# A change to a kernel

A Trainium2 kernel in raw Bass. Each change is traced through the code before it is run; then its result is given, and at the end why.

## The inputs

From the reference program:

~~~python
kernel_name = 'mk_hybrid_d1_jaxref_r8_1c411d'
~~~

The reference program's inputs, by name, type and shape:

~~~text
L0_attn_a_x: float32 [16, 256, 128]
L0_attn_a_W_q: float32 [128, 128]
L0_attn_a_W_k: float32 [128, 128]
L0_attn_a_W_v: float32 [128, 128]
L0_attn_b_qkv_w: float32 [384, 128]
L0_attn_b_qkv_b: float32 [384]
L0_attn_b_out_w: float32 [128, 128]
L0_attn_b_out_b: float32 [128]
L0_ffn_gate_w: float32 [128, 8]
L0_ffn_gate_b: float32 [8]
L0_ffn_sh_w1: float32 [128, 512]
L0_ffn_sh_b1: float32 [512]
L0_ffn_sh_w2: float32 [512, 128]
L0_ffn_sh_b2: float32 [128]
L0_ffn_ew1: float32 [8, 128, 512]
L0_ffn_eb1: float32 [8, 512]
L0_ffn_ew2: float32 [8, 512, 128]
L0_ffn_eb2: float32 [8, 128]
~~~

## The kernel

This version passes the check below. Parts that the changes do not touch are left out, as marked.

~~~python
from contextlib import ExitStack
import concourse.bass as bass
from concourse import mybir
F32 = mybir.dt.float32
F16 = mybir.dt.float16
I32 = mybir.dt.int32
ALU = mybir.AluOpType
ACT = mybir.ActivationFunctionType
AX_X = mybir.AxisListType.X
ds = bass.ds
def build(nc, x, W_q, W_k, W_v, qkv_w, qkv_b, out_w, out_b, gate_w, gate_b, sh_w1, sh_b1, sh_w2,
          sh_b2, ew1, eb1, ew2, eb2, out):
    NBATCH, SEQ, D = x.shape
    P = 128
    T = NBATCH * SEQ // P
    CB = SEQ // P
    E, _, I = ew1.shape
    NE = E + 1
    CH = I // P
    TOPK = 2
    BT = 2
    BR = BT * P
    NBLK = (TOPK * T * P + E * (BR - 1)) // BR
# ... lines 24 to 34 left out
    NG = 4
    GT, GB = T // NG, NBATCH // NG
    PARTS = ((0, 2 * GT), (2 * GT, GT), (3 * GT, GT))
    STORES = ((0, 4), (4, 4), (8, 4), (12, 2), (14, 2))
    NEXT = ((0, 2), (2, 2), (4, 4), (8, 8), (16, 8), (24, 8))
    NHEAD, HD = 16, D // 16
    HG = NHEAD // 4
    assert (D, CB, HD) == (128, 2, 8) and REST == 3 and NS % 4 == 0 and GB == 4
    XS = 8.0
    WS = 64.0
    PS = XS * WS
# ... lines 46 to 58 left out
    with ctx:
        def sb(name, shape, dt):
            return ctx.enter_context(nc.sbuf_tensor(name, shape, dt))
        def sem(name):
            return ctx.enter_context(nc.semaphore(name))
        xres = sb("xres", [P, T, D], F32)
        xn = sb("xn", [P, T, D], F32)
        hl = sb("hl", [P, T, RW], F16)
        xT = sb("xT", [P, T, 2 * P], F16)
        w1s = sb("w1s", [P, NE, 2, I], F16)
        w2s = sb("w2s", [P, E, 2, CH * D], F16)
        w2f = sb("w2f", [P, CH * D], F32)
        bt = sb("bt", [P, BN], F16)
# ... lines 72 to 78 stand in the diff
        ident16 = sb("ident16", [P, P], F16)
        ident32 = sb("ident32", [P, P], F32)
        upper16 = sb("upper16", [P, P], F16)
# ... lines 82 to 88 stand in the diff
        ids_c = sb("ids_c", [P, T], F32)
# ... lines 90 to 95 left out
        msum = sb("msum", [P, 3, E], F16)
# ... lines 97 to 102 stand in the diff
        stats = sb("stats", [P, T, 6], F32)
        mean = sb("mean", [P, T], F32)
        var = sb("var", [P, T], F32)
        gap = sb("gap", [P, T], F32)
        rstd = sb("rstd", [P, T], F32)
# ... lines 108 to 119 stand in the diff
        xg = sb("xg", [P, 4, 2 * BR], F16)
        yst = sb("yst", [P, 4, BT, D], F32)
        gy = sb("gy", [P, 4, 4, D], F32)
# ... lines 123 to 151 left out
        ps = ctx.enter_context(nc.psum_tensor("ps", [P, 8, 512], F32))
# ... lines 153 to 179 left out
        vx = sb("vx", [P, 2, CB, NHEAD, 32], F32)
# ... lines 181 to 187 left out
        attn = h32[:, 1, 0:CB * D].rearrange("p (c d) -> p c d", c=CB)
# ... lines 189 to 198 stand in the diff
        wdiag = hl[:, :, :].rearrange("p t n -> p (t n)").bitcast(F32)[:, 0:T * D].rearrange(
            "p (k t d) -> p k t d", k=TOPK, t=T // 2)
        xnb = yst[:, :, :, :].rearrange("p u t d -> p (u t) d")
        wstage = h32[:, :, :].rearrange("p u (w n) -> p u w n", w=2)
        wnat = part(20 * D, 7 * D).rearrange("p (i d) -> p i d", d=D)
        b1nat = part(27 * D, D)[0:NE * CH, :]
        gstage = part(28 * D, E)
        xd = x.rearrange("b (p c) d -> p b (c d)", p=P)
        od = out.rearrange("b (p c) d -> p b (c d)", p=P)
        xrows = xres[:, :, :].rearrange("p (b c) d -> p b (c d)", c=CB)
        BIASES, col = [], 0
        for at, n, b in ((B2, D, sh_b2), (BV, D, qkv_b[2 * D:3 * D]), (BO, D, out_b), (BQK, D, qkv_b[0:D]),
                         (BQK + D, D, qkv_b[D:2 * D]), (BG, E, gate_b)):
            rows = min(P, n)
            BIASES.append((at, n, rows, col, b.rearrange("(p c) -> p c", p=rows)))
# ... lines 214 to 219 stand in the diff
        bias_lo = sem("bias_lo")
        bias_rows = sem("bias_rows")
        ewt_in = [sem(f"ewt_in{u}") for u in range(2)]
# ... lines 223 to 228 stand in the diff
        gate_split = sem("gate_split")
# ... lines 230 to 233 left out
        class Ln:
            stats = sem("ln_stats")
            var = sem("ln_var")
# ... lines 237 to 258 left out
        class Post:
# ... lines 260 to 284 left out
            y_landed = [(s, 16 * TOPK) for s in y_in] + [
                (s, 16 * (len(range(v, NBLK, 4)) + TOPK)) for v, s in enumerate(load)]
# ... lines 287 to 297 stand in the diff
            done = sem("a_done")
        class Moe:
            def __init__(self, r):
# ... lines 301 to 322 left out
                self.turn = sem(f"m{r}_turn")
                self.xg = sem(f"m{r}_xg")
                self.y_out = [sem(f"m{r}_y_out{u}") for u in range(4)]
                self.half = sem(f"m{r}_half")
# ... lines 327 to 336 stand in the diff
        class Att:
# ... lines 338 to 391 left out
        LAST = NBATCH - 1
# ... lines 393 to 425 left out
        def group(ap, g):
            return ap[:, ds(GT * g, GT), :]
        def next_group(ap, g):
            return ap[:, ds(*NEXT[g]), :]
        def batches(ap, g):
            return ap[:, ds(GB * g, GB), :]
        def laid_rows(par, r, last, at=0):
# ... lines 433 to 443 left out
        def two(ap, t):
# ... lines 445 to 454 stand in the diff
            sp.dma_start(b1nat[0:E * CH, :], eb1.rearrange("e (c p) -> (e c) p", p=P)).then_inc(wnat_in, 16)
            sp.dma_start(b1nat[E * CH:NE * CH, :], sh_b1.rearrange("(c p) -> c p", p=P)).then_inc(wnat_in, 16)
            for at, n, rows, c, b in BIASES:
                sp.dma_start(bnat[0:rows, c:c + n // rows], b).then_inc(bias_in, 16)
            sp.dma_start(b2s[:, :, :], eb2.unsqueeze(0).to_broadcast([P, E, D])).then_inc(b2_in, 16)
            def expert(e, u, w1, w2):
                sp.dma_start(wstage[:, u, 0, :], w1).then_inc(ewt_in[u], 16)
                sp.dma_start(wstage[:, u, 1, :].rearrange("p (c d) -> p c d", c=CH), w2).then_inc(ewt_in[u], 16)
            def one(w, e):
# ... lines 464 to 481 stand in the diff
                sp.dma_start(laid_rows(par, 3, [[1, 2 * SEQ]]), fixed[:, :]).then_inc(fixed_in, 16)
            def store_rows():
# ... lines 484 to 490 stand in the diff
                    sp.wait_ge(m.y, 2 + m.ahead + n + 1)
                    sp.dma_start(ys[:, ds(n, 1), :, :], yst[:, u:u + 1, :, :]).then_inc(m.y_out[u], 16)
# ... lines 493 to 579 left out
        def _(pool):
# ... lines 581 to 593 left out
# ... lines 594 to 600 stand in the diff
            pool.memset(fixed[:, 0:SEQ], 0.0)
# ... lines 602 to 608 stand in the diff
# ... lines 609 to 617 left out
            pool.memset(reset[:, :, 0:1], 0.0).then_inc(const_made, 1)
            pool.memset(bt[:, :], 0.0).then_inc(const_made, 1)
            pool.wait_ge(const_made, 1)
# ... lines 621 to 629 stand in the diff
                    pool.tensor_tensor(o, wstage[:, u, w, :], cWS[:, 0:1].to_broadcast([P, I]),
                                       ALU.mult).then_inc(pool_step, 1)
                for n, w, dst in ((1, 0, w1s), (2, 1, w2s))[:1 if shared else 2]:
                    pool.wait_ge(pool_step, before + n)
                    pool.tensor_copy(half(dst, e, 0), wstage[:, u, w:w + 1, :]).then_inc(pool_step, 1)
                pool.wait_ge(pool_step, before + (3 if shared else 4))
                last = pool.tensor_tensor(half(w1s, e, 1), wstage[:, u, 0:1, :], half(w1s, e, 0), ALU.subtract)
# ... lines 637 to 654 stand in the diff
                def fetch_rows(f):
                    if f >= 4:
                        pool.wait_ge(m.turn, f - 3)
# ... lines 658 to 738 left out
            def over(ap, axis, n):
                shape = list(ap.shape)
                shape.insert(axis, n)
                return ap.unsqueeze(axis).to_broadcast(shape)
# ... lines 743 to 833 left out
        def _(pe):
# ... lines 835 to 848 stand in the diff
                            last = pe.transpose(LB[u][:, o:o + P],
# ... lines 850 to 857 stand in the diff
                        hi, lo = xT[:, t, 0:P], xT[:, t, P:2 * P]
                        mm(o, hi, gws[:, 0, :], True, False)
                        mm(o, hi, gws[:, 1, :], False, False)
                        mm(o, lo, gws[:, 0, :], False, False)
                        last = mm(o, cXS[:, 0:P], bt[:, BG:BG + E], False, True)
                    return last
# ... lines 864 to 906 stand in the diff
                    for h in range(2):
                        at = c * 2 * P + h * P
# ... lines 909 to 933 left out
            def moe_blocks(r):
# ... lines 935 to 979 left out
                def number(g, u):
                    pe.wait_ge(m.onehot, g + 1)
                    pe.wait_ge(m.numbered, g + 1)
                    for c in range(4):
# ... lines 984 to 990 stand in the diff
                    else:
                        pe.wait_ge(Post.load[u], 16 * (i + 1))
                    for h in range(2):
                        for t in range(BT):
                            o = h * BR + t * P
                            f = slice(h * D, (h + 1) * D)
                            last = pe.transpose(TB[u % 2][:, o:o + P],
                                                grow[:, BT * u + t, f] if r == 0 else erow[:, u, t, f], ident16[:, :])
                    last.then_inc(m.turn, 1)
# ... lines 1000 to 1054 left out
                    up(m.ahead + n, u, e, xg[:, u, 0:BR], xg[:, u, BR:2 * BR])
# ... lines 1056 to 1061 stand in the diff
                up_routed(1, 1, es[1])
                for n in range(NBLK):
                    if n + 2 < NBLK:
                        up_routed(n + 2, (n + 2) % 4, es[(n + 2) % 8])
                    if n + 3 < NBLK:
                        turn(n + 3, (n + 3) % 4, (n + 3) // 4)
                        if (n + 3) % 4 == 0:
                            at = (n + 3) % 8
# ... lines 1070 to 1082 left out
                    last.then_inc(Post.weighed, 1)
# ... lines 1084 to 1089 stand in the diff
                        up_shared(n + 2)
# ... lines 1091 to 1118 left out
            def project(body, b):
                project_on(attn_fill(body, "QK"), b)
# ... lines 1121 to 1262 left out
            def attn_end(body, b):
                weigh(b, b % 2, 3, 0)
                weigh(b, b % 2, 3, 1)
                turn_back(body, b, 0)
# ... lines 1267 to 1276 stand in the diff
            attention(attn_start, attn_body, attn_end)
# ... lines 1278 to 1305 stand in the diff
                scaled_rows(3)
                for g in range(2, NG):
                    hi(g)
                    for b in range(GB * (g - 2), GB * (g - 1)):
                        copy_out(b)
# ... lines 1311 to 1334 stand in the diff
                act.activation(rstd[:, gs], var[:, gs], ACT.Sqrt, bias=epsx[:, 0:1], scale=1.0 / (D * XS * XS))\
                    .then_inc(Post.std, 1)
# ... lines 1337 to 1527 left out
            def attn_end(body, b):
                sums_out(b, 1)
                attn_hi(body)
# ... lines 1531 to 1547 stand in the diff
        @block.vector
        def _(dve):
            def over(ap, axis, n):
                shape = list(ap.shape)
                shape.insert(axis, n)
                return ap.unsqueeze(axis).to_broadcast(shape)
            def tile_stats(b):
# ... lines 1555 to 1587 stand in the diff
                    for t in range(GT * g, GT * (g + 1)):
                        last = dve.scalar_tensor_tensor(xn[:, t, :], xres[:, t, :], mean[:, t:t + 1],
                                                        rstd[:, t:t + 1].to_broadcast([P, D]),
# ... lines 1591 to 1664 stand in the diff
                    Route.steps += 1
                    ins.then_inc(Post.step, 1)
# ... lines 1667 to 1818 left out
            def moe_blocks(r):
# ... lines 1820 to 1889 left out
                def invert():
                    result_shared(2)
                    for g in range(T // 4):
                        onehot(g, g % 2)
                        if g % 2:
                            result_shared(3 + g // 2)
                    link(dve.tensor_tensor(bexp[:, :, :], over(e8[1][:, :], 1, NBLK), over(iota_f[:, 0:NBLK], 2, E),
                                           ALU.is_le))
                    link(dve.tensor_reduce(bexpf[:, :], bexp[:, :, :], AX_X, ALU.add))
                    link(dve.tensor_scalar(bexp_i[:, :], bexpf[:, :], float(E - 1), None, ALU.min))
                    dve.tensor_copy(slot_i[:, :, :], slot[:, :, :])
                    dve.wait_ge(m.index, T // 4 + 1)
                    dve.tensor_scalar(tok_i[:, :], IDX, float(MIDDLE), None, ALU.add).then_inc(m.tok, 1)
                    for n in range(7, m.ahead):
                        result_shared(n)
# ... lines 1905 to 2002 left out
                if r == 0:
# ... lines 2004 to 2009 stand in the diff
                    combine_gathered(0)
# ... lines 2011 to 2111 left out
            def moments(b):
                dve.wait_ge(Att.done, b + 1)
                tile_stats(b)
# ... lines 2115 to 2188 left out
            def attn_end(body, b):
                normalise(body, b, 0)
                normalise(body, b, 1)
# ... lines 2192 to 2210 stand in the diff
_INS = ['L0_attn_a_x', 'L0_attn_a_W_q', 'L0_attn_a_W_k', 'L0_attn_a_W_v', 'L0_attn_b_qkv_w', 'L0_attn_b_qkv_b',
# ... lines 2212 to 2228 left out
~~~

## The check

Each version is built for the chip and then run in the instruction-level simulator with its race detector on. The run must end, and the outputs must be finite and agree with the reference within bounds. A version can fail by a data race, a semaphore race, a deadlock, NaN or inf, wrong values, a read of memory that it has not written, or a refusal by the build. The simulator fills memory that was never written with NaN and refuses most reads of bytes that still belong to an earlier tile.

## Change 1, to the kernel above

~~~diff
--- before.py
+++ after.py
@@ -72,7 +72,8 @@
         b1T = sb("b1T", [P, NE * CH], F32)
         b2s = sb("b2s", [P, E, D], F32)
         gws = sb("gws", [P, 2, E], F16)
-        waT = sb("waT", [P, 2, 3 * D], F16)
+        wa32 = sb("wa32", [P, 3 * D], F32)
+        wsum = sb("wsum", [P, 3], F32)
         wbT = sb("wbT", [P, 2, 4 * D], F16)
         fixed = sb("fixed", [P, 2 * SEQ], F16)
         scratch = sb("scratch", [P, 4096], F32)
@@ -82,7 +83,6 @@
         ones16 = sb("ones16", [P, P], F16)
         cXS = sb("cXS", [P, SEQ], F16)
         zero16 = sb("zero16", [P, P], F16)
-        onesC = sb("onesC", [P, P], F32)
         iota_i = sb("iota_i", [P, P], I32)
         iota_f = sb("iota_f", [P, P], F32)
         iota16 = sb("iota16", [P, P], F16)
@@ -97,6 +97,7 @@
         pad = sb("pad", [P, RW], F16)
         eps = sb("eps", [P, 1], F32)
         epsx = sb("epsx", [P, 1], F32)
+        epsq = sb("epsq", [P, 1], F32)
         cWS = sb("cWS", [P, 1], F32)
         warm = sb("warm", [P, 1], F32)
         reset = sb("reset", [P, E, T], F32)
@@ -108,12 +109,15 @@
         shift = sb("shift", [P, T], F32)
         varx = sb("varx", [P, GT], F32)
         nhalf = sb("nhalf", [P, GT], F32)
-        least = sb("least", [P, 1], F32)
         bnat = sb("bnat", [P, 56], F32)
         bhi = sb("bhi", [P, 56], F16)
         blo = sb("blo", [P, 56], F16)
-        ssq = sb("ssq", [P, 2, CB, 2], F32)
-        rnorm = sb("rnorm", [P, 2, CB, 2], F32)
+        ssq = sb("ssq", [P, 2, 2 * CB, 2], F32)
+        rnorm = sb("rnorm", [P, 2, 2 * CB, 2], F32)
+        kscale = sb("kscale", [P, 2, 2 * CB], F32)
+        deviation = sb("deviation", [P, T], F32)
+        least = sb("least", [P, T], F32)
+        vscale = sb("vscale", [P, T], F32)
         h32 = sb("h32", [P, 2, CH * BR], F32)
         hhi = sb("hhi", [P, 2, CH * BR], F16)
         hlo = sb("hlo", [P, 2, CH * BR], F16)
@@ -189,10 +193,11 @@
         ahi, alo = xg[:, 0, 0:SEQ], xg[:, 1, 0:SEQ]
         def part(at, n, dt=F32):
             return scratch[:, at:at + n].bitcast(dt) if dt != F32 else scratch[:, at:at + n]
-        junk = part(0, 4 * D).rearrange("p (n d) -> p n d", n=4)
-        qvs = part(4 * D, 8 * D).rearrange("p (u c j d) -> p u c j d", u=2, c=CB, j=2)
-        kv = part(12 * D, 4 * D).rearrange("p (u c d) -> p u c d", u=2, c=CB)
-        qg = part(16 * D, 4 * D).rearrange("p (u c d) -> p u c d", u=2, c=CB)
+        junk = hlo[:, :, :].rearrange("p u n -> p (u n)").bitcast(F32).rearrange("p (n d) -> p n d", n=8)
+        qvs = gy[:, :, :, :].rearrange("p v (c j) d -> p v c j d", c=CB)
+        kv = part(4 * D, 8 * D).rearrange("p (v c d) -> p v c d", v=4, c=CB)
+        qg = part(12 * D, 8 * D).rearrange("p (v c d) -> p v c d", v=4, c=CB)
+        xT32 = xn
         grow = part(0, 8 * D, F16).rearrange("p (u n) -> p u n", u=8)
         ytok_of = [part(0, 4 * TOPK * GC * D).rearrange("p (v k c d) -> p v k c d", v=4, k=TOPK, c=GC),
                    xn[:, :, :].rearrange("p (v k c) d -> p v k c d", v=4, k=TOPK)]
@@ -214,6 +219,7 @@
             col += n // rows
         NBIAS = col
         x_in = [sem(f"x_in{g}") for g in range(NG)]
+        wa_in = sem("wa_in")
         wnat_in = sem("wnat_in")
         bias_in = sem("bias_in")
         bias_hi = sem("bias_hi")
@@ -223,6 +229,7 @@
         ewt_used = sem("ewt_used")
         const_made = sem("const_made")
         pool_step = sem("pool_step")
+        wa_made = sem("wa_made")
         wT_turned = sem("wT_turned")
         wT_hi = sem("wT_hi")
         wT_lo = sem("wT_lo")
@@ -287,11 +294,9 @@
             weighed = sem("p_weighed")
         class Mix:
             qkv = sem("a_qkv")
-            qv = sem("a_qv")
             ssq = sem("a_ssq")
             std = sem("a_std")
-            clamped = sem("a_clamped")
-            rnorm = sem("a_rnorm")
+            inverse = sem("a_inverse")
             kv = sem("a_kv")
             mean = sem("a_mean")
             qg = sem("a_qg")
@@ -327,10 +332,21 @@
                 self.last = sem(f"m{r}_last")
         VBATCH = (NBATCH - 7, NBATCH - 5, NBATCH - 3, NBATCH - 1)
         SBATCH = [b for b in range(NBATCH) if b not in VBATCH]
-        def copied(r, b):
+        def copied(b):
             if b in VBATCH:
-                return Ln.xTv, len(VBATCH) * r + VBATCH.index(b) + 1
-            return Ln.xT, len(SBATCH) * r + SBATCH.index(b) + 1
+                return Ln.xTv, VBATCH.index(b) + 1
+            return Ln.xT, NBATCH + SBATCH.index(b) + 1
+        def qkv_bank(b, c):
+            return ps[:, 2 * (b % 2) + c, :]
+        def qkv_banks(b):
+            return ps[:, 2 * (b % 2):2 * (b % 2) + 2, :]
+        def gate_bank(b):
+            return ps[:, 4 + b % 2, 0:D]
+        def turned_x(b):
+            return ps[:, 6 + b % 2, 0:2 * P]
+        WB = ps[:, 0, :]
+        B1 = ps[:, 1, 0:NE * CH]
+        wb32 = yst[:, 0:2, :, :].rearrange("p u t d -> p (u t d)")
         moe = [Moe(r) for r in range(2)]
         def landed(n):
             return moe[0].rows[n % 4], 16 * (BT * len(range(n % 4, NBLK, 4)) + n // 4 + 1)
@@ -445,10 +461,11 @@
             return ap[:, ds(2 * t, 2), :]
         @block.sync
         def _(sp):
-            for g in range(NG):
+            sp.dma_start(batches(xrows, 0), batches(xd, 0)).then_inc(x_in[0], 16)
+            for i, w in enumerate((W_q, W_k, W_v)):
+                sp.dma_start(wnat[:, i, :], w).then_inc(wa_in, 16)
+            for g in range(1, NG):
                 sp.dma_start(batches(xrows, g), batches(xd, g)).then_inc(x_in[g], 16)
-            for i, w in enumerate((W_q, W_k, W_v)):
-                sp.dma_start(wnat[:, i, :], w).then_inc(wnat_in, 16)
             sp.dma_start(wnat[:, 3:6, :], qkv_w.rearrange("(m p) d -> p m d", p=P)).then_inc(wnat_in, 16)
             sp.dma_start(wnat[:, 6, :], out_w).then_inc(wnat_in, 16)
             sp.dma_start(gstage, gate_w).then_inc(wnat_in, 16)
@@ -464,18 +481,18 @@
                 return w[ds(e, 1), :, :].rearrange("a p n -> (a p) n")
             def two_of(e):
                 return one(ew1, e), one(ew2, e).rearrange("(c p) d -> p c d", p=P)
-            for u in range(2):
-                expert(u, u, *two_of(u))
-            with sp.Fori(0, (E - 2) // 2) as i:
-                for u in range(2):
-                    sp.wait_ge(ewt_used, 2 * i + u + 1)
-                    expert(0, u, *two_of(2 * i + 2 + u))
+            expert(E, 0, sh_w1, sh_w2.rearrange("(c p) d -> p c d", p=P))
+            expert(0, 1, *two_of(0))
+            for e in range(1, E - 2):
+                sp.wait_ge(ewt_used, e)
+                expert(e, (e + 1) % 2, *two_of(e))
             sp.wait_ge(bias_lo, 1)
             for at, n, rows, c, b in BIASES:
                 for r, half in ((0, bhi), (1, blo)):
                     sp.dma_start(bt[r:r + 1, at:at + n], half[0:rows, c:c + n // rows]).then_inc(bias_rows, 16)
-            sp.wait_ge(ewt_used, E - 1)
-            expert(E, 0, sh_w1, sh_w2.rearrange("(c p) d -> p c d", p=P))
+            for e in range(E - 2, E):
+                sp.wait_ge(ewt_used, e)
+                expert(e, (e + 1) % 2, *two_of(e))
             sp.wait_ge(const_made, 2)
             sp.dma_start(block_rows(E * ER), pads()).then_inc(Post.padded, 16)
             for par in range(2):
@@ -484,7 +501,7 @@
                 m, l = moe[0], Ln
                 rows = rows_dram.rearrange("(t p) n -> p t n", p=P)
                 for g in range(NG):
-                    sp.wait_ge(l.lo, NG + g + 1)
+                    sp.wait_ge(l.lo, g + 1)
                     sp.dma_start(group(rows, g), group(hl, g)[:, :, 0:2 * D]).then_inc(m.rows_out, 16)
                 ys = y_dram.rearrange("(n k p) d -> p n k d", p=P, k=BT)
                 def store(n, u):
@@ -594,7 +611,6 @@
             pool.memset(ident32[:, :], 0.0)
             pool.memset(upper16[:, :], 1.0)
             pool.memset(reset[:, :, :], 1.0)
-            pool.memset(onesC[:, :], 1.0 / (SEQ * PS))
             pool.memset(ones16[:, :], 1.0)
             pool.memset(cXS[:, :], XS)
             pool.memset(zero16[:, :], 0.0)
@@ -602,7 +618,7 @@
             pool.memset(fixed[:, SEQ:2 * SEQ], KX)
             pool.memset(cWS[:, :], WS)
             pool.memset(nhalf[:, :], -0.5)
-            pool.memset(least[:, :], PS * 1e-12)
+            pool.memset(epsq[:, :], 1e-5 * SEQ * SEQ)
             pool.memset(epsx[:, :], 1e-5 / (XS * XS))
             link(pool.memset(eps[:, :], 1e-5))
             for m in (ident16, ident32):
@@ -621,9 +637,8 @@
             link(pool.tensor_tensor(iota_m[:, :], iota_m[:, :], iota_f[:, 0:E], ALU.add))
             def half(w, e, h):
                 return w[:, ds(e, 1), h, :]
-            def split_expert(e, u, loads):
-                before = steps[0] + 4 * e
-                shared = isinstance(e, int)
+            def split_expert(e, u, loads, shared=False):
+                before = steps[0] + (0 if shared else 4 * e)
                 pool.wait_ge(ewt_in[u], loads)
                 for n, w in ((1, 0), (2, 1)):
                     o = w2f[:, :] if shared and w else wstage[:, u, w, :]
@@ -637,18 +652,21 @@
                 if not shared:
                     last = pool.tensor_tensor(half(w2s, e, 1), wstage[:, u, 1:2, :], half(w2s, e, 0), ALU.subtract)
                 last.then_inc(ewt_used, 1)
-            with pool.Fori(0, E // 2) as i:
-                for u in range(2):
-                    split_expert(2 * i + u, u, 32 * (i + 1))
-            split_expert(E, 0, 32 * (E // 2 + 1))
-            steps[0] += 4 * NE - 1
+            split_expert(E, 0, 32, shared=True)
+            steps[0] += 3
+            with pool.Fori(0, E // 2 - 1) as i:
+                split_expert(2 * i, 1, 32 * (i + 1))
+                split_expert(2 * i + 1, 0, 32 * (i + 2))
+            for g in range(NG):
+                pool.wait_ge(Ln.hi, g + 1)
+                pool.tensor_tensor(group(xres, g), group(xres, g), group(xn, g), ALU.add).then_inc(Ln.added, 1)
+            split_expert(E - 2, 1, 32 * (E // 2))
+            split_expert(E - 1, 0, 32 * (E // 2 + 1))
+            steps[0] += 4 * E
             link(pool.memset(vx[:, :, :, :, :], 0.0))
             pool.memset(vx[:, :, :, :, HD:HD + 1], 1.0).then_inc(slots_made, 1)
             def moe_rows():
-                m, l = moe[0], Ln
-                for g in range(NG):
-                    pool.wait_ge(l.hi, NG + g + 1)
-                    pool.tensor_tensor(group(xres, g), group(xres, g), group(xn, g), ALU.add).then_inc(l.added, 1)
+                m = moe[0]
                 for u in range(4):
                     pool.sem_inc(m.y_out[u], 16)
                 pool.wait_ge(m.tok, 1)
@@ -835,14 +853,10 @@
             def mm(o, a, b, start, stop):
                 return pe.matmul(o, a, b, start=start, stop=stop)
             pe.wait_ge(const_made, 1)
-            pe.wait_ge(wnat_in, 8 * 16)
-            for i in range(7):
-                pe.transpose(ps[:, i // 4, P * (i % 4):P * (i % 4 + 1)], wnat[:, i, :], ident32[:, :])
-            pe.transpose(ps[:, 1, 3 * P:3 * P + NE * CH], b1nat, ident32[0:NE * CH, 0:NE * CH]).then_inc(wT_turned, 1)
-            def norm_turns(r, gate):
-                l, first = Ln, r * NBATCH
+            def norm_turns():
+                l = Ln
                 def turn(b, u, g):
-                    pe.wait_ge(l.lo, NG * r + g + 1)
+                    pe.wait_ge(l.lo, g + 1)
                     for c in range(CB):
                         for h in range(2):
                             o = c * 2 * P + h * P
@@ -850,8 +864,6 @@
                                                 hl[:, 2 * b + c, h * D:(h + 1) * D], ident16[:, :])
                     last.then_inc(l.turned, 1)
                 def logits(b):
-                    if not gate:
-                        return
                     for c in range(CB):
                         t = 2 * b + c
                         o = GATE[:, E * t:E * (t + 1)]
@@ -864,43 +876,66 @@
                 for b in range(GB):
                     turn(b, b, 0)
                 for b in range(NBATCH):
-                    if gate or b + GB < NBATCH:
-                        pe.wait_ge(*copied(r, b))
+                    pe.wait_ge(*copied(b))
                     if b + GB < NBATCH:
                         turn(b + GB, b % GB, b // GB + 1)
                     last = logits(b)
-                if gate:
-                    last.then_inc(moe[r - 1].logits, 1)
+                last.then_inc(moe[0].logits, 1)
             def mix():
-                pe.wait_ge(wT_lo, 1)
-                for b in NBATCH - 2, NBATCH - 1:
-                    pe.wait_ge(*copied(0, b))
-                def project(b, u):
+                def turn(b):
+                    if b % GB == 0:
+                        pe.wait_ge(x_in[b // GB], 16)
+                    if b >= 2:
+                        pe.wait_ge(Ln.xT, b - 1)
                     for c in range(CB):
-                        t = 2 * b + c
-                        o = ps[:, 2 * u + c, 0:3 * D]
-                        hi, lo = xT[:, ds(t, 1), 0:P], xT[:, ds(t, 1), P:2 * P]
-                        mm(o, hi, waT[:, 0, :], True, False)
-                        mm(o, hi, waT[:, 1, :], False, False)
-                        last = mm(o, lo, waT[:, 0, :], False, True)
+                        last = pe.transpose(turned_x(b)[:, c * P:(c + 1) * P], xres[:, CB * b + c, :], ident32[:, :])
+                    last.then_inc(Ln.turned, 1)
+                def mixing_weights():
+                    pe.wait_ge(wa_made, 2)
+                    for i in range(3):
+                        last = pe.transpose(ps[:, 0, P * i:P * (i + 1)], wnat[:, i, :], ident32[:, :])
+                    last.then_inc(wa_made, 1)
+                def other_weights():
+                    pe.wait_ge(wnat_in, 5 * 16)
+                    pe.wait_ge(Mix.kv, NBATCH - 1)
+                    for i in range(4):
+                        pe.transpose(WB[:, P * i:P * (i + 1)], wnat[:, 3 + i, :], ident32[:, :])
+                    pe.transpose(B1, b1nat, ident32[0:NE * CH, 0:NE * CH]).then_inc(wT_turned, 1)
+                def project(b):
+                    pe.wait_ge(Ln.xT, b + 1)
+                    if b >= 2:
+                        pe.wait_ge(Mix.kv, b - 1)
+                    for c in range(CB):
+                        last = mm(qkv_bank(b, c)[:, 0:3 * D], xT32[:, CB * b + c, :], wa32[:, :], True, True)
                     last.then_inc(Mix.qkv, 1)
-                def mean(b, u):
+                def mean(b):
                     pe.wait_ge(Mix.kv, b + 1)
-                    if not (isinstance(b, int) and b < 2):
+                    pe.wait_ge(Mix.inverse, 3 * (b // 2) + 3)
+                    if b >= 2:
                         pe.wait_ge(Mix.qg, b - 1)
-                    mm(ps[:, 4 + u, 0:D], onesC[:, :], kv[:, u, 0, :], True, False)
-                    mm(ps[:, 4 + u, 0:D], onesC[:, :], kv[:, u, 1, :], False, True).then_inc(Mix.mean, 1)
-                project(0, 0)
-                project(1, 1)
-                for b in range(2):
-                    mean(b, b)
-                    project(b + 2, b)
-                with pe.Fori(1, NBATCH // 2 - 1) as i:
-                    for u in range(2):
-                        mean(2 * i + u, u)
-                        project(2 * i + u + 2, u)
-                mean(NBATCH - 2, 0)
-                mean(NBATCH - 1, 1)
+                    for c in range(CB):
+                        at = CB * (b % 2) + c
+                        last = mm(gate_bank(b), kscale[:, b // 2 % 2, at:at + 1].to_broadcast([P, P]),
+                                  kv[:, b % 4, c, :], c == 0, c == CB - 1)
+                    last.then_inc(Mix.mean, 1)
+                turn(0)
+                turn(1)
+                mixing_weights()
+                turn(2)
+                pe.wait_ge(wa_made, 4)
+                project(0)
+                turn(3)
+                project(1)
+                for p in range(NBATCH // 2):
+                    for b in (2 * p, 2 * p + 1):
+                        if b + 2 < NBATCH:
+                            project(b + 2)
+                        if b + 4 < NBATCH:
+                            turn(b + 4)
+                    if p == NBATCH // 2 - 1:
+                        other_weights()
+                    mean(2 * p)
+                    mean(2 * p + 1)
             def post_turn(o, b):
                 pe.wait_ge(Post.lo, b // GB + 1)
                 for c in range(CB):
@@ -984,7 +1019,7 @@
                         for k in range(TOPK):
                             last = mm(IDX, onerow[:, u, c, k, :], oneblk[:, u, c, k, :], False, False)
                     last.then_inc(m.index, 1)
-                pe.wait_ge(ewt_used, NE)
+                pe.wait_ge(ewt_used, 1)
                 def turn(n, u, i):
                     if r == 0:
                         pe.wait_ge(m.rows[u], 16 * BT * (i + 1))
@@ -1056,6 +1091,7 @@
                 if r == 1:
                     turn(0, 0, 0)
                 turn(1, 1, 0)
+                pe.wait_ge(ewt_used, NE)
                 es = list(experts(0, 4))
                 up_routed(0, 0, es[0])
                 turn(2, 2, 0)
@@ -1084,6 +1120,7 @@
                 for n in range(m.ahead, NS):
                     if r == 0 and n == NS - 1:
                         next_turn(0)
+                        pe.wait_ge(wT_lo, 1)
                         project_on(ps[:, 5, :], 0)
                     down_shared(n)
                     if n + 2 < NS:
@@ -1267,10 +1304,10 @@
                 turn_back(body, b, 1)
                 turn_attn(body, b)
                 out_project(body, b)
-            norm_turns(0, False)
             mix()
+            pe.wait_ge(gate_split, 2)
             pe.wait_ge(bias_rows, 2 * 16 * len(BIASES))
-            norm_turns(1, True)
+            norm_turns()
             moe_blocks(0)
             pe.wait_ge(slots_made, 1)
             pe.wait_ge(moe[0].y, 2 + NBLK + NS)
@@ -1278,28 +1315,26 @@
             moe_blocks(1)
         @block.scalar
         def _(act):
-            def std(r):
-                l, first = Ln, r * NBATCH
-                act.wait_ge(l.var, r + 1)
-                act.activation(rstd[:, :], var[:, :], ACT.Sqrt, bias=eps[:, 0:1], scale=1.0 / D).then_inc(l.by_act, 1)
-            def norm(r):
-                l, first = Ln, r * NBATCH
+            def norm():
+                l = Ln
                 def scaled_rows(g):
-                    act.wait_ge(l.rstd, 2 * r + 2)
+                    act.wait_ge(l.rstd, 3)
                     for t in range(GT * g, GT * (g + 1)):
                         last = act.activation(xn[:, t, :], xres[:, t, :], ACT.Identity, bias=shift[:, t:t + 1],
                                               scale=rstd[:, t:t + 1])
                     last.then_inc(l.by_act, 1)
                 def hi(g):
                     if g % 2:
-                        act.wait_ge(l.by_act, 3 * r + g // 2 + 2)
+                        act.wait_ge(l.by_act, g // 2 + 3)
                     else:
-                        act.wait_ge(l.norm, 2 * r + g // 2 + 1)
+                        act.wait_ge(l.norm, g // 2 + 1)
                     act.activation(group(hl, g)[:, :, 0:D], group(xn, g), ACT.Copy, scale=XS).then_inc(l.hi, 1)
                 def copy_out(b):
-                    act.wait_ge(l.turned, first + b + 1)
+                    act.wait_ge(l.turned, NBATCH + b + 1)
                     act.activation(two(xT, b), LB[b % GB][:, 0:4 * P].rearrange("p (c f) -> p c f", c=CB),
                                    ACT.Copy).then_inc(l.xT, 1)
+                act.wait_ge(l.var, 2)
+                act.activation(rstd[:, :], var[:, :], ACT.Sqrt, bias=eps[:, 0:1], scale=1.0 / D).then_inc(l.by_act, 1)
                 scaled_rows(1)
                 hi(0)
                 hi(1)
@@ -1311,24 +1346,55 @@
                 for b in SBATCH[2 * GB:]:
                     copy_out(b)
             def mix():
-                def norms(b, u):
+                def copy_x(b):
+                    act.wait_ge(Ln.turned, b + 1)
+                    act.activation(two(xT32, b), turned_x(b).rearrange("p (c n) -> p c n", c=CB), ACT.Copy)\
+                        .then_inc(Ln.xT, 1)
+                def deviations():
+                    act.wait_ge(Ln.var, 1)
+                    act.activation(deviation[:, :], var[:, :], ACT.Sqrt, bias=epsq[:, 0:1], scale=SEQ * SEQ / D)\
+                        .then_inc(Ln.by_act, 1)
+                def sums(b):
                     act.wait_ge(Mix.qkv, b + 1)
+                    if b >= 4:
+                        act.wait_ge(Mix.qg, b - 3)
+                    bank = qkv_banks(b)[:, :, 0:3 * D].rearrange("p c (j d) -> p c j d", d=D)
+                    act.activation(qvs[:, b % 4, :, :, :], bank[:, :, 0:3:2, :], ACT.Copy)
                     for c in range(CB):
                         for j in range(2):
-                            last = act.activation(junk[:, 2 * c + j, :], ps[:, 2 * u + c, j * D:(j + 1) * D],
-                                                  ACT.Square, accum_out=ssq[:, u, c, j:j + 1])
+                            at = CB * (b % 2) + c
+                            last = act.activation(junk[:, 4 * (b % 2) + 2 * c + j, :], qkv_bank(b, c)[:, j * D:(j + 1) * D],
+                                                  ACT.Square, accum_out=ssq[:, b // 2 % 2, at, j:j + 1])
                     last.then_inc(Mix.ssq, 1)
-                    act.wait_ge(Mix.ssq, b + 1)
-                    if not (isinstance(b, int) and b < 2):
-                        act.wait_ge(Mix.qg, b - 1)
-                    act.activation(rnorm[:, u, :, :], ssq[:, u, :, :], ACT.Sqrt).then_inc(Mix.std, 1)
-                    bank = ps[:, 2 * u:2 * u + 2, 0:4 * D].rearrange("p c (j d) -> p c j d", d=D)
-                    act.activation(qvs[:, u, :, :, :], bank[:, :, 0:3:2, :], ACT.Copy).then_inc(Mix.qv, 1)
-                norms(0, 0)
-                norms(1, 1)
-                with act.Fori(1, NBATCH // 2) as i:
-                    for u in range(2):
-                        norms(2 * i + u, u)
+                def roots(p):
+                    act.wait_ge(Mix.ssq, 2 * p + 2)
+                    if p >= 2:
+                        act.wait_ge(Mix.qg, 2 * p - 2)
+                    act.activation(rnorm[:, p % 2, :, :], ssq[:, p % 2, :, :], ACT.Sqrt).then_inc(Mix.std, 1)
+                def other_weights():
+                    act.wait_ge(wT_turned, 1)
+                    act.activation(b1T[:, :], B1, ACT.Copy)
+                    act.activation(wb32, WB, ACT.Copy, scale=WS)
+                    act.activation(wbT[:, 0, :], WB, ACT.Copy, scale=WS).then_inc(wT_hi, 1)
+                copy_x(0)
+                copy_x(1)
+                act.wait_ge(wa_made, 3)
+                act.activation(wa32[:, :], ps[:, 0, 0:3 * D], ACT.Copy).then_inc(wa_made, 1)
+                copy_x(2)
+                for p in range(NBATCH // 2):
+                    for b in (2 * p, 2 * p + 1):
+                        sums(b)
+                        if b == 0:
+                            copy_x(3)
+                            deviations()
+                        if b % 2:
+                            roots(p)
+                        if b + 4 < NBATCH:
+                            copy_x(b + 4)
+                    if p == 1:
+                        act.wait_ge(wnat_in, 5 * 16)
+                        act.activation(gws[:, 0, :], gstage, ACT.Copy, scale=WS).then_inc(gate_split, 1)
+                other_weights()
             def post_std(g):
                 act.wait_ge(Post.var, g + 1)
                 gs = ds(GT * g, GT)
@@ -1531,17 +1597,8 @@
                 post_exp(1)
             act.wait_ge(const_made, 1)
             act.activation(warm[:, :], eps[:, 0:1], ACT.Sqrt)
-            std(0)
-            act.wait_ge(wT_turned, 1)
-            act.activation(b1T[:, :], ps[:, 1, 3 * P:3 * P + NE * CH], ACT.Copy)
-            act.activation(waT[:, 0, :], ps[:, 0, 0:3 * D], ACT.Copy, scale=WS)
-            act.activation(wbT[:, 0, 0:D], ps[:, 0, 3 * D:4 * D], ACT.Copy, scale=WS)
-            act.activation(wbT[:, 0, D:4 * D], ps[:, 1, 0:3 * D], ACT.Copy, scale=WS)
-            act.activation(gws[:, 0, :], gstage, ACT.Copy, scale=WS).then_inc(wT_hi, 1)
-            norm(0)
             mix()
-            std(1)
-            norm(1)
+            norm()
             moe_blocks(0)
             attention(attn_start, attn_body, attn_end)
             moe_blocks(1)
@@ -1555,33 +1612,28 @@
                 for c in range(CB):
                     last = dve.bn_stats(stats[:, ds(2 * b + c, 1), :], xres[:, ds(2 * b + c, 1), :])
                 last.then_inc(Ln.stats, 1)
-            for g in range(NG):
-                dve.wait_ge(x_in[g], 16)
-                for b in range(GB * g, GB * (g + 1)):
-                    tile_stats(b)
-            def weights_lo():
-                dve.wait_ge(wT_hi, 1)
-                dve.scalar_tensor_tensor(waT[:, 1, :], ps[:, 0, 0:3 * D], WS, waT[:, 0, :], ALU.mult, ALU.subtract)
-                dve.scalar_tensor_tensor(wbT[:, 1, 0:D], ps[:, 0, 3 * D:4 * D], WS, wbT[:, 0, 0:D],
-                                         ALU.mult, ALU.subtract)
-                dve.scalar_tensor_tensor(wbT[:, 1, D:4 * D], ps[:, 1, 0:3 * D], WS, wbT[:, 0, D:4 * D],
-                                         ALU.mult, ALU.subtract)
-                dve.scalar_tensor_tensor(gws[:, 1, :], gstage, WS, gws[:, 0, :], ALU.mult, ALU.subtract)\
-                    .then_inc(wT_lo, 1)
-            def norm(r):
-                l, first = Ln, r * NBATCH
-                dve.wait_ge(l.stats, (r + 1) * NBATCH)
+            def centre():
+                dve.wait_ge(wa_in, 3 * 16)
+                dve.tensor_reduce(wsum[:, :], wnat[:, 0:3, :], AX_X, ALU.add).then_inc(wa_made, 1)
+                dve.wait_ge(wa_made, 1)
+                dve.scalar_tensor_tensor(wnat[:, 0:3, :], over(wsum[:, :], 2, D), -1.0 / D, wnat[:, 0:3, :],
+                                         ALU.mult, ALU.add).then_inc(wa_made, 1)
+            def merge_moments(n):
                 dve.tensor_tensor(mean[:, :], stats[:, :, 1], stats[:, :, 4], ALU.add)
                 dve.tensor_tensor(var[:, :], stats[:, :, 2], stats[:, :, 5], ALU.add)
-                dve.tensor_tensor(gap[:, :], stats[:, :, 1], stats[:, :, 4], ALU.subtract).then_inc(l.merge, 1)
-                dve.wait_ge(l.merge, 2 * r + 1)
+                dve.tensor_tensor(gap[:, :], stats[:, :, 1], stats[:, :, 4], ALU.subtract).then_inc(Ln.merge, 1)
+                dve.wait_ge(Ln.merge, 2 * n + 1)
                 dve.tensor_scalar(mean[:, :], mean[:, :], 0.5, None, ALU.mult)
-                dve.tensor_tensor(gap[:, :], gap[:, :], gap[:, :], ALU.mult).then_inc(l.merge, 1)
-                dve.wait_ge(l.merge, 2 * r + 2)
-                dve.scalar_tensor_tensor(var[:, :], gap[:, :], D / 4.0, var[:, :], ALU.mult, ALU.add).then_inc(l.var, 1)
-                dve.wait_ge(l.by_act, 3 * r + 1)
+                dve.tensor_tensor(gap[:, :], gap[:, :], gap[:, :], ALU.mult).then_inc(Ln.merge, 1)
+                dve.wait_ge(Ln.merge, 2 * n + 2)
+                dve.scalar_tensor_tensor(var[:, :], gap[:, :], D / 4.0, var[:, :], ALU.mult, ALU.add).then_inc(Ln.var, 1)
+            def norm():
+                l = Ln
+                dve.wait_ge(l.stats, 2 * NBATCH)
+                merge_moments(1)
+                dve.wait_ge(l.by_act, 2)
                 dve.reciprocal(rstd[:, :], rstd[:, :]).then_inc(l.rstd, 1)
-                dve.wait_ge(l.rstd, 2 * r + 1)
+                dve.wait_ge(l.rstd, 2)
                 dve.scalar_tensor_tensor(shift[:, :], mean[:, :], -1.0, rstd[:, :], ALU.mult, ALU.mult)\
                     .then_inc(l.rstd, 1)
                 def norm_rows(g):
@@ -1591,74 +1643,103 @@
                                                         ALU.subtract, ALU.mult)
                     last.then_inc(l.norm, 1)
                 def lo(g):
-                    dve.wait_ge(l.hi, NG * r + g + 1)
+                    dve.wait_ge(l.hi, g + 1)
                     h = group(hl, g)
                     dve.scalar_tensor_tensor(h[:, :, D:2 * D], group(xn, g), XS, h[:, :, 0:D],
                                              ALU.mult, ALU.subtract).then_inc(l.lo, 1)
                 def copy_out(b):
-                    dve.wait_ge(l.turned, first + b + 1)
+                    dve.wait_ge(l.turned, NBATCH + b + 1)
                     dve.tensor_copy(two(xT, b), LB[b % GB][:, 0:4 * P].rearrange("p (c f) -> p c f", c=CB))\
                         .then_inc(l.xTv, 1)
                 norm_rows(0)
                 norm_rows(2)
-                if r == 0:
-                    weights_lo()
                 for g in range(NG):
                     lo(g)
                 for b in VBATCH:
                     copy_out(b)
             def mix():
-                def clamp(b, u):
-                    dve.wait_ge(Mix.std, b + 1)
-                    dve.scalar_tensor_tensor(rnorm[:, u, :, :], rnorm[:, u, :, :], 1.0,
-                                             least[:, :].unsqueeze(2).to_broadcast([P, CB, 2]), ALU.mult, ALU.max)\
-                        .then_inc(Mix.clamped, 1)
-                def invert(b, u):
-                    dve.wait_ge(Mix.clamped, b + 1)
-                    dve.reciprocal(rnorm[:, u, :, :], rnorm[:, u, :, :]).then_inc(Mix.rnorm, 1)
-                def front(b, u):
-                    dve.wait_ge(Mix.rnorm, b + 1)
-                    dve.wait_ge(Mix.qv, b + 1)
+                def scales():
+                    dve.wait_ge(Ln.by_act, 1)
+                    dve.tensor_scalar(least[:, :], deviation[:, :], 1e-12 / SEQ, None, ALU.mult)
+                    dve.reciprocal(vscale[:, :], deviation[:, :]).then_inc(Ln.rstd, 1)
+                def products(b):
+                    dve.wait_ge(Mix.ssq, b + 1)
+                    dve.tensor_tensor(kv[:, b % 4, :, :], qkv_banks(b)[:, :, D:2 * D], qvs[:, b % 4, :, 1, :], ALU.mult)\
+                        .then_inc(Mix.kv, 1)
+                def invert(p):
+                    ts = slice(2 * CB * p, 2 * CB * (p + 1))
+                    n = rnorm[:, p % 2, :, :]
+                    dve.wait_ge(Mix.std, p + 1)
+                    if p == 0:
+                        dve.wait_ge(Ln.rstd, 1)
+                    dve.scalar_tensor_tensor(n, n, 1.0, over(least[:, ts], 2, 2), ALU.mult, ALU.max)\
+                        .then_inc(Mix.inverse, 1)
+                    dve.wait_ge(Mix.inverse, 3 * p + 1)
+                    dve.reciprocal(n, n).then_inc(Mix.inverse, 1)
+                    dve.wait_ge(Mix.inverse, 3 * p + 2)
+                    dve.tensor_tensor(kscale[:, p % 2, :], n[:, :, 1], vscale[:, ts], ALU.mult).then_inc(Mix.inverse, 1)
+                def gated(b):
+                    dve.wait_ge(Mix.mean, b + 1)
                     for c in range(CB):
-                        last = dve.scalar_tensor_tensor(kv[:, u, c, :], ps[:, 2 * u + c, D:2 * D], rnorm[:, u, c, 1:2],
-                                                        qvs[:, u, c, 1, :], ALU.mult, ALU.mult)
-                    last.then_inc(Mix.kv, 1)
-                def back(b, u, c):
-                    if c == 0:
-                        dve.wait_ge(Mix.mean, b + 1)
-                    return dve.scalar_tensor_tensor(qg[:, u, c, :], qvs[:, u, c, 0, :], rnorm[:, u, c, 0:1],
-                                                    ps[:, 4 + u, 0:D], ALU.mult, ALU.mult)
-                def add(b, u):
+                        last = dve.scalar_tensor_tensor(qg[:, b % 4, c, :], qvs[:, b % 4, c, 0, :],
+                                                        rnorm[:, b // 2 % 2, CB * (b % 2) + c, 0:1],
+                                                        gate_bank(b), ALU.mult, ALU.mult)
+                    last.then_inc(Mix.qg, 1)
+                def add(b):
                     dve.wait_ge(Mix.qg, b + 1)
-                    dve.scalar_tensor_tensor(two(xres, b), qg[:, u, :, :], 1.0, two(xres, b), ALU.mult, ALU.add)\
+                    dve.scalar_tensor_tensor(two(xres, b), qg[:, b % 4, :, :], 1.0, two(xres, b), ALU.mult, ALU.add)\
                         .then_inc(Mix.done, 1)
                 def moments(b):
                     dve.wait_ge(Mix.done, b + 1)
                     tile_stats(b)
-                def step(b, u):
-                    ahead = not (isinstance(b, int) and b == LAST)
+                def gate_lo():
+                    dve.wait_ge(gate_split, 1)
+                    dve.scalar_tensor_tensor(gws[:, 1, :], gstage, WS, gws[:, 0, :], ALU.mult, ALU.subtract)\
+                        .then_inc(gate_split, 1)
+                for g in range(NG):
+                    dve.wait_ge(x_in[g], 16)
+                    for b in range(GB * g, GB * (g + 1)):
+                        tile_stats(b)
+                    if g == 0:
+                        centre()
+                dve.wait_ge(Ln.stats, NBATCH)
+                merge_moments(0)
+                products(0)
+                scales()
+                products(1)
+                invert(0)
+                for p in range(NBATCH // 2):
+                    b = 2 * p
+                    ahead = p + 1 < NBATCH // 2
                     if ahead:
-                        clamp(b + 1, 1 - u)
-                    back(b, u, 0)
+                        products(b + 2)
+                    gated(b)
+                    if p > 0:
+                        moments(b - 1)
+                    add(b)
                     if ahead:
-                        invert(b + 1, 1 - u)
-                    back(b, u, 1).then_inc(Mix.qg, 1)
+                        products(b + 3)
+                    gated(b + 1)
+                    moments(b)
+                    add(b + 1)
+                    if p == 0:
+                        split_biases()
+                    if p == 3:
+                        gate_lo()
                     if ahead:
-                        front(b + 1, 1 - u)
-                    if not (isinstance(b, int) and b == 0):
-                        moments(b - 1)
-                    add(b, u)
-                clamp(0, 0)
-                invert(0, 0)
-                front(0, 0)
-                step(0, 0)
-                step(1, 1)
-                with dve.Fori(1, NBATCH // 2 - 1) as i:
-                    for u in range(2):
-                        step(2 * i + u, u)
-                step(LAST - 1, 0)
-                step(LAST, 1)
+                        invert(p + 1)
                 moments(LAST)
+            def split_biases():
+                dve.wait_ge(bias_in, 16 * len(BIASES))
+                dve.wait_ge(const_made, 2)
+                dve.tensor_scalar(bhi[:, 0:NBIAS - 1], bnat[:, 0:NBIAS - 1], WS, None, ALU.mult)
+                dve.tensor_scalar(bhi[0:E, NBIAS - 1:NBIAS], bnat[0:E, NBIAS - 1:NBIAS], WS, None, ALU.mult)\
+                    .then_inc(bias_hi, 1)
+                dve.wait_ge(bias_hi, 1)
+                dve.scalar_tensor_tensor(blo[:, 0:NBIAS - 1], bnat[:, 0:NBIAS - 1], WS, bhi[:, 0:NBIAS - 1],
+                                         ALU.mult, ALU.subtract)
+                dve.scalar_tensor_tensor(blo[0:E, NBIAS - 1:NBIAS], bnat[0:E, NBIAS - 1:NBIAS], WS,
+                                         bhi[0:E, NBIAS - 1:NBIAS], ALU.mult, ALU.subtract).then_inc(bias_lo, 1)
             class Route:
                 steps = 0
                 def made(ins):
@@ -2004,6 +2085,8 @@
                     route_all()
                     invert()
                     weigh_all()
+                    dve.wait_ge(wT_hi, 1)
+                    dve.tensor_tensor(wbT[:, 1, :], wb32, wbT[:, 0, :], ALU.subtract).then_inc(wT_lo, 1)
                     gathered()
                     for n in range(m.ahead, NS - 3):
                         result_shared(n)
@@ -2192,19 +2275,8 @@
                 attn_lo(body, b)
                 add_result(body, b)
                 moments(b)
-            norm(0)
-            dve.wait_ge(bias_in, 16 * len(BIASES))
-            dve.wait_ge(const_made, 2)
-            dve.tensor_scalar(bhi[:, 0:NBIAS - 1], bnat[:, 0:NBIAS - 1], WS, None, ALU.mult)
-            dve.tensor_scalar(bhi[0:E, NBIAS - 1:NBIAS], bnat[0:E, NBIAS - 1:NBIAS], WS, None, ALU.mult)\
-                .then_inc(bias_hi, 1)
-            dve.wait_ge(bias_hi, 1)
-            dve.scalar_tensor_tensor(blo[:, 0:NBIAS - 1], bnat[:, 0:NBIAS - 1], WS, bhi[:, 0:NBIAS - 1],
-                                     ALU.mult, ALU.subtract)
-            dve.scalar_tensor_tensor(blo[0:E, NBIAS - 1:NBIAS], bnat[0:E, NBIAS - 1:NBIAS], WS,
-                                     bhi[0:E, NBIAS - 1:NBIAS], ALU.mult, ALU.subtract).then_inc(bias_lo, 1)
             mix()
-            norm(1)
+            norm()
             moe_blocks(0)
             attention(attn_start, attn_body, attn_end)
             moe_blocks(1)
~~~

### Trace

1. Hunks in diff order.
- Buffers: `waT`, `onesC` and the [P,1] `least` go. `wa32`, `wsum`, `epsq`, `kscale`, `deviation`, `vscale` and a [P,T] `least` come, and `ssq`/`rnorm` double.
- Views: `junk` moves to `hlo`, `qvs` to `gy`, `kv`/`qg` widen in `scratch`, `xT32` is `xn`, `wb32` is `yst[:, 0:2]`.
- Semaphores: `wa_in`, `wa_made` and `Mix.inverse` arrive; `copied`, `Ln.xT`, `Ln.turned`, `Ln.hi`, `Ln.lo`, `Ln.by_act`, `Ln.rstd` are recounted.
- Banks: qkv 0-3, gate 4-5, turned x 6-7, `WB` 0, `B1` 1.
- SP and Pool: shared expert E is staged first; the residual adds move ahead of experts E-2 and E-1.
- PE, ACT, DVE: `mix` is rewritten on raw x with centred weights. PE's `ewt_used` wait is split into 1 and, later, NE.

2. Shapes. `(D, CB, HD) == (128, 2, 8)` gives SEQ=256, and `GB == 4` gives NBATCH=16, T=32, GT=8. `junk` needs CH*BR/8 = 128, so CH=4 and I=512. E=8 gives NBLK = (8192+2040)//256 = 39, used below for hand counts. `kv` covers scratch 4D..12D, `qg` 12D..20D, `wnat` starts at 20D: disjoint. `qvs` from `gy` is [P,4,2,2,128]. `wb32` is 2*2*128 = 512 columns, equal to `WB`. SBUF growth is small, since `waT` (1536 bytes) and `wa32` (1536 bytes) balance and `onesC` goes.

3. Is the arithmetic the same? `centre` subtracts each weight row's mean, so raw x times the centred row equals centred x times the row. `deviation` is SEQ*std, `least` is std*1e-12, `vscale` is 1/(SEQ*std). `kscale` carries the inverse k norm and v's scale, and the ones-style matmul sums over tokens. The q norm needs no rstd. Values agree.

4. `wa_made`: DVE makes 1 and 2, PE waits 2 and makes 3, ACT waits 3 and makes 4, PE waits 4 before `project(0)` overwrites bank 0. The chain is linear, so no wait can be met by the wrong increment.

5. Can `mix` deadlock? PE trip p=0: `project(2)` needs `Mix.kv` 1, from `products(0)` after `sums(0)`; `turn(4)` needs `Ln.xT` 3; `project(3)` needs kv 2, from `products(1)` after `scales`, which needs `deviations`, issued right after `sums(0)`. ACT's `copy_x(4)` needs `turn(4)`, already reachable. `mean(0)` needs inverse 3 from `invert(0)`, which needs `roots(0)` after `sums(1)`. Trip p=1: `mean(2)` needs inverse 6, from `invert(1)` after `roots(1)`; `sums(3)` needs `project(3)`, issued in trip 0. Last trip: no project or turn; `other_weights` waits kv 15, and `products(14)` precedes it. It closes without a cycle.

6. Reuse of slots in `mix`. `project(b)` waits kv b-1, so `products(b-2)` is over, and that had waited on ACT's ssq. `sums(b)` waits qg b-3, so `gated(b-4)` finished with its `qvs` slot. `kv[b%4]` is rewritten after DVE met `Mix.mean` b-3. `rnorm` at `roots(p)` waits qg 2p-2, exactly the batches of p-2. Gate banks wait qg b-1. `turn(b)` waits `Ln.xT` b-1. `WB`/`B1` overwrite banks 0-1 of batch 14 after kv 15. All close on those numbers.

7. Recounts. `by_act`: deviations 1, sqrt 2, `scaled_rows` 3 and 4, matching `g // 2 + 3`. `rstd`: 1, then 2, 3, matching ACT's wait for 3. `Ln.xT` gets 16 in `mix`, then `NBATCH + SBATCH.index(b) + 1`. `Ln.stats` reaches 32. These close.

8. Expert staging. Use order is E,0,1,...,7. `expert(e, (e + 1) % 2)` replaces the occupant e-2, whose use is number e, matching `sp.wait_ge(ewt_used, e)`. Load counts: slot 1 gets e=0,2,4,6 at 32,64,96,128; slot 0 gets E,1,3,5,7 at 32,64,96,128,160. Pool asks 32*(E//2)=128 for expert 6 and 160 for expert 7. Pool steps are 3 then 4 per expert. Within staging this closes. Pool waiting on `Ln.hi` before expert 6 is safe too, since `Ln.hi` needs no expert.

9. Who else writes the staging bytes? `wstage = h32[:, :, :].rearrange("p u (w n) -> p u w n", w=2)`, so slot u is all of `h32[:, u]`, the [P, 2, CH*BR] buffer shaped as the hidden block of BR=256 rows by CH chunks. Before the change, `pe.wait_ge(ewt_used, NE)` stood ahead of every moe matmul, so no hidden value could exist while Pool still read `wstage`. Now that place has `pe.wait_ge(ewt_used, 1)`, and the NE wait comes only before `up_routed(0, 0, es[0])`.

10. Do shared blocks run between the two waits? Routed results are counted `2 + m.ahead + n + 1`, so `m.ahead` shared blocks precede them. DVE's `invert()` calls `result_shared(2)` onward before it makes `m.tok`, on which the row gathers of the routed turns depend. Thus several shared up-projections, with activations and downs, occur with only `ewt_used` >= 1.

11. Is Pool finished by then through another chain? After `Ln.hi` 4 Pool still runs the last `Ln.added` add, then `split_expert(E - 2, 1, ...)` and `split_expert(E - 1, 0, ...)`. Each scales `wstage[:, u, w, :]` in place and reads it back with `tensor_copy` and `subtract`. PE meanwhile needs only `Ln.lo`, `copied(b)`, `gate_split` and `bias_rows`, all independent of these splits. `Ln.added` precedes both splits, so a `result_shared` waiting on it proves nothing about them. The Trainium skill's architecture page states that engines run in parallel and are ordered only by semaphores. The activation of the first shared blocks into `h32[:, 0]` and `h32[:, 1]` is thus unordered with Pool's writes and reads of experts 7 and 6.

12. The activation lines are left out, and could hold their own `ewt_used` wait. The old PE wait made one needless, and no ACT hunk adds one.

13. Remaining: `xT32` on `xn` is rewritten only after DVE's `mix` ended. Pool's add to `xres` group g follows `Ln.hi` g+1, after that group's normalisation. `wb32` in `yst` is read before `gathered()`; whether `result_shared` writes `yst` is left out, and the printed stores take `yst` for routed blocks only. `junk` in `hlo` is ACT's own scratch, finished before norm.

14. Weighing: `mix` closes on counts, banks and order. The relaxed PE wait leaves `h32`/`wstage` shared by Pool's last two splits and the shared hidden activations without a semaphore. The forecast is a data race there, with some doubt left for the unprinted activation lines.

Verdict before the run: it fails with a data race (chance of passing: 27 in 100).

### Result

The version failed with a data race.

~~~text
RaceCondition: Single-core race (core 0)
WRITE(h32) without proper synchronization with prior op READ(h32) which is Pool instruction #90, but this WRITE is only synchronized with Pool instructions through #65.
Prior Instruction I-775 :  PL TensorCopy wait:S[pool_step]>=34 out=[dt.float16@w1s_set+7168:[[9216, 128], [1, 512]]] in=[dt.float32@h32_set:[[2048, 128], [1, 512]]]  update:S[pool_step]++1
Current Instruction I-15757 : ACT Activation wait:S[m0_up]>=1 out=[dt.float32@h32_set:[[2048, 128], [1, 256]]] in=[dt.float32@ps_set+1024:[[4096, 128], [1, 256]], dt.float32@b1T_set+32:[[36, 128], [1, 1]], 0.001953125, 0] func=ActivationFunctionType.Gelu_apprx_tanh 
~~~

## Trying a fix

Step 11 found this. Pool #90 reads expert 7 (`w1s_set+7168`, 7 × 1024) from `h32`; ACT's Gelu, with shared bias `b1T_set+32`, is synchronized only through Pool #65. ACT writes the bytes, so ACT needs `ewt_used` at NE; PE's early start can stay.

~~~diff
--- before.py
+++ after.py
@@ -1600,4 +1600,5 @@
             mix()
             norm()
+            act.wait_ge(ewt_used, NE)
             moe_blocks(0)
             attention(attn_start, attn_body, attn_end)
~~~

Nine splits raise `ewt_used` to exactly NE, so the wait covers every Pool access to `wstage` before the first hidden activation. Pool's last splits need `Ln.hi` at 4, which ACT makes before this wait, and staging loads need nothing from the moe blocks, so no cycle forms. The remaining risk is a second race in left-out moe lines, such as those over `yst`, `gy` or `hlo`, hidden until now. Chance of passing: 77 in 100.

The patched version passed the check.

The run confirms that `act.wait_ge(ewt_used, NE)` cures the race in the simulator's check (the patched version was not run on a chip) and that none of the feared races over `yst`, `gy` or `hlo` is reported. The wait gives up the overlap of ACT's moe work with Pool's last two splits, while PE keeps its early start. PE's matmuls on hidden values still wait for ACT. Raising `pe.wait_ge(ewt_used, 1)` to `NE` (not run) would restore the old order, but would take back PE's early start.

## Why change 1 failed

The deciding rule is from the Trainium skill's architecture page: engines run in parallel and are ordered only by semaphores, so an engine that overwrites a buffer another engine has used needs a wait, its own or through another engine, that covers the earlier reads and writes. Before the change, `pe.wait_ge(ewt_used, NE)` in the earlier place gave that order through PE. On a chip (not run), expert 7 could get wrong weights if the overlap occurs.

The trace in hindsight. The forecast was right. Steps 9 to 11 decided it. The message shows the pair for expert 7 in `h32[:, 0]`; it does not show the one for expert 6 in `h32[:, 1]`, which the patched wait covers as well.

One reason in step 8 is false: `Ln.hi` does need experts. ACT's `hi(3)` comes after `copy_out(0)` to `copy_out(3)`, whose turns PE issues only after `bias_rows`, and SP issues those rows only after `ewt_used` 5. The conclusion holds, since those five uses precede the `Ln.hi` waits on Pool. Experts 6 and 7 are uses 8 and 9, which `bias_rows` does not imply. Step 5 also passes over `copy_x(3)`, which stands between `sums(0)` and `deviations`; it closes no cycle.

Step 12 left open a wait in the left-out activation lines; the result settles it, as no hidden wait closed the gap. Step 9's "ahead of every moe matmul" and step 10's order of shared blocks rested partly on left-out lines. Step 13's doubt over `yst` was not settled by the message, but the patched version keeps that use and passes. The run showed no second fault.

To carry over. When a change weakens or moves a semaphore wait so that work starts earlier, list every buffer the wait protected, aliased views such as `wstage` over `h32` included, and not only the data the new wait names.
